# A change to a kernel

A Trainium2 kernel in raw Bass. Each change is traced through the code before it is run; then its result is given, and at the end why.

## The inputs

From the reference program:

~~~python
kernel_name = 'mk_recurrent_d1_jaxref_r8_af17d4'
~~~

The reference program's inputs, by name, type and shape:

~~~text
L0_attn_hidden_states: float32 [16, 512, 128]
L0_attn_past_states: float32 [2, 1, 256, 128]
L0_attn_Wq: float32 [128, 128]
L0_attn_bq: float32 [128]
L0_attn_Wk: float32 [128, 128]
L0_attn_bk: float32 [128]
L0_attn_Wv: float32 [128, 128]
L0_attn_bv: float32 [128]
L0_attn_Wo: float32 [128, 128]
L0_attn_bo: float32 [128]
L0_attn_Wrq: float32 [128, 128]
L0_attn_brq: float32 [128]
L0_attn_Wrk: float32 [128, 128]
L0_attn_brk: float32 [128]
L0_attn_Wrv: float32 [128, 128]
L0_attn_brv: float32 [128]
L0_attn_Wg: float32 [256, 128]
L0_attn_bg: float32 [128]
L0_ffn_w_gate: int32 [384, 128]
L0_ffn_w_up: int32 [384, 128]
L0_ffn_w_down: int32 [128, 384]
~~~

## The kernel

This version passes the check below. Parts that the changes do not touch are left out, as marked.

~~~python
from contextlib import ExitStack
import concourse.bass as bass
from concourse import mybir
F32 = mybir.dt.float32
F32R = mybir.dt.float32r
I32 = mybir.dt.int32
ALU = mybir.AluOpType
ACT = mybir.ActivationFunctionType
AX_X = mybir.AxisListType.X
BATCH = 16
S = 512
H = 128
HEADS = 16
D = H // HEADS
PAST = 2
HIDDEN = 384
NB = HIDDEN // 128
ST = S // 128
SCALE = 1.0 / float(D) ** 0.5
DEQUANT = 0.007874015718698502
EPS = 1e-5
PARTS = 2
LANES = 4
QUERY_HIGH, QUERY_LOW = slice(0, 3, 2), 1
KEY_HIGH, KEY_LOW = slice(0, 2), 2
MAX_LANE = 3
QUAD = 4
STACK = D * LANES
MAXIMA_ORDER = (2, 3, 0, 1)
SCORES_ORDER = (0, 1, 2, 3)
GROUPS = HEADS // QUAD
FIRST_HEAD = [0, 8, 4, 12]
BEATS = GROUPS * ST
TILES = QUAD * BEATS
RING = 3
SECOND_OLDEST = (57, 59)
LAG = 4
PBUF = 4
SLOT = D + 1
def stage(kind, n):
    if kind == "own":
        return n if n in (0, 1, 2) else 2 * n - 2 if n == BATCH - 1 else 2 * n - 1
    return 2 * n + 3 if n in (0, BATCH - 3) else 2 * n + 1 if n == BATCH - 1 else 2 * n + 2
def rq_buffer(i):
    return 2 if i == BATCH - 1 else i % 2
def o_buffer(i):
    return 2 if i in (0, BATCH - 1) else i % 2
def ring():
    order, last = list(range(RING)), {b: b - RING for b in range(RING)}
    banks, before = [], []
    for n in range(TILES):
        bank = order.pop(1 if n in SECOND_OLDEST else 0)
        order.append(bank)
        banks.append(bank)
        before.append(last[bank])
        last[bank] = n
    assert TILES % RING == 1 and order == list(range(RING))
    return banks, before
BANK, BEFORE = ring()
def in_ring(s, n):
    return TILES * s + (BEFORE[n] + 1)
class Slot:
    def __init__(self, probs, maxima, small, pool, sync, stats=None):
        self.probs, self.maxima, self.small = probs, maxima, small
        self.pool, self.sync, self.stats = pool, sync, stats
    def maxima_of(self, b):
        if self.probs is None:
            return (self.maxima, b) if self.maxima and b < BEATS - LAG else None
        if b < LAG:
            return self.probs, BEATS - LAG + b
        return (self.maxima, b - LAG) if self.maxima else None
def odd_slot(i):
    small = {0: ("xnT", i + 1), 1: ("ctx past 3", i - 2), 3: ("q", i + 1), 4: ("k", i + 1),
             5: ("max own 1", i), 6: ("ffn y", i), 7: ("rctxT", i - 2), 9: ("gate", i - 2), 12: ("fin", i - 2),
             13: ("max past 0", i - 1), 14: ("v", i + 1), 15: ("ctx own 0", i)}
    pool = [("rsum", i - 2), ("max own 1", i), ("split q", i + 1), ("split k", i + 1), ("mix", i - 2),
            ("gated", i - 2), ("max past 0", i - 1)]
    sync = [("load x", i + 2), ("max own 1", i), ("store g", i), ("stack q", i + 1), ("stack k", i + 1),
            ("store out", i - 2), ("max past 0", i - 1)]
    return Slot(("own", i), ("past", i - 1), small, pool, sync)
def even_slot(i):
    small = {1: ("ffn gate 0", i + 1), 2: ("ctx own 1", i), 3: ("ctxT", i), 4: ("o", i),
             5: ("max past 1", i - 1), 6: ("ctx past 0", i - 1), 7: ("rq", i), 8: ("ffn up 0", i + 1),
             9: ("ffn gate 1", i + 1), 10: ("ctx past 1", i - 1), 11: ("ffn up 1", i + 1),
             12: ("max own 0", i + 1), 13: ("ffn gate 2", i + 1), 14: ("ctx past 2", i - 1),
             15: ("ffn up 2", i + 1)}
    pool = [("max past 1", i - 1), ("split rq", i), ("max own 0", i + 1), ("xn", i + 2)]
    sync = [("load late", i - 1), ("max past 1", i - 1), ("stack rq", i), ("max own 0", i + 1)]
    return Slot(("past", i - 1), ("own", i + 1), small, pool, sync, stats=(4, i + 2))
def numbered(*tasks):
    return {b: (name, i) for i, beats in tasks for b, name in beats.items()}
def listed(*tasks):
    return [(name, i) for name, i in tasks]
def ffn(*beats):
    return dict(zip(beats, ("ffn gate 0", "ffn up 0", "ffn gate 1", "ffn up 1", "ffn gate 2", "ffn up 2")))
CTX_PAST = {6: "ctx past 0", 10: "ctx past 1", 14: "ctx past 2"}
def first_slots():
    return [
        Slot(None, None,
             numbered((0, {0: "xnT", 1: "q", 2: "k", 3: "v", 4: "past T", 5: "past k"})),
             listed(("xn", 0), ("xn", 1), ("split past", 0)),
             listed(("load x", 1), ("stack q", 0), ("stack k", 0), ("stack past", 0)),
             stats=(5, 1)),
        Slot(None, ("own", 0),
             numbered((0, {0: "past v", **ffn(1, 2, 3, 4, 5, 6), 9: "max own 0", 12: "ffn y"}),
                      (1, {7: "xnT", 8: "q", 10: "k", 11: "v"})),
             listed(("max own 0", 0), ("split q", 1), ("split k", 1), ("xn", 2)),
             listed(("load x", 2), ("max own 0", 0), ("stack q", 1), ("stack k", 1), ("store g", 0)), stats=(8, 2)),
        Slot(("own", 0), ("own", 1),
             numbered((0, {5: "max own 1", 10: "ctx own 0"}),
                      (1, {**ffn(0, 1, 2, 3, 4, 6), 7: "ffn y", 13: "max own 0"}),
                      (2, {8: "xnT", 9: "q", 11: "k", **ffn(12, 14, 15)})),
             listed(("max own 1", 0), ("split q", 2), ("max own 0", 1), ("split k", 2)),
             listed(("load x", 3), ("max own 1", 0), ("store g", 1), ("max own 0", 1), ("stack q", 2), ("stack k", 2))),
# ... lines 115 to 120 left out
        Slot(("own", 2), ("past", 0),
             numbered((0, {13: "max past 0"}), (1, {1: "ctx own 1", 3: "ctxT", 4: "o", 6: "rq"}),
                      (2, {5: "max own 1", 10: "ctx own 0"}), (3, {7: "xnT", 8: "q", 9: "k", 11: "v", **ffn(12, 14)})),
             listed(("max own 1", 2), ("split rq", 1), ("split q", 3), ("max past 0", 0), ("split k", 3)),
             listed(("max own 1", 2), ("stack rq", 1), ("stack q", 3), ("max past 0", 0), ("stack k", 3)),
# ... lines 126 to 137 left out
def last_slots():
    L = BATCH - 1
    a = odd_slot(L - 2)
    a.small.update(numbered((L - 1, dict(zip([b for b in range(BEATS) if b not in a.small and b > 2][-3:], ("ffn gate 0", "ffn up 0", "ffn gate 1"))))))
    a.stats = (8, L)
    return [
        a,
        Slot(("past", L - 3), ("own", L - 1),
             numbered((L - 3, {5: "max past 1", **CTX_PAST}), (L - 2, {1: "ctx own 1", 11: "ctxT", 12: "o", 15: "rq"}),
                      (L - 1, {0: "ffn up 1", 2: "ffn gate 2", 3: "ffn up 2", 13: "max own 0"}),
                      (L, {4: "xnT", 7: "q", 8: "k", 9: "v"})),
             listed(("xn", L), ("max past 1", L - 3), ("split q", L), ("split k", L), ("max own 0", L - 1)),
             listed(("load late", L - 3), ("max past 1", L - 3), ("stack q", L), ("stack k", L), ("max own 0", L - 1))),
# ... lines 151 to 180 left out
FIRST_PAIR = 3
def all_slots():
    steady = []
    for n in range(FIRST_PAIR, BATCH - 3):
        steady += [odd_slot(n), even_slot(n)]
    return first_slots() + steady + last_slots()
def build(nc, x, past, weights, columns, rows, w_gate, w_up, w_down, out):
    with ExitStack() as ctx:
        def sb(name, shape, dt):
            return ctx.enter_context(nc.sbuf_tensor(name, shape, dt))
        def psum(name, shape, dt):
            return ctx.enter_context(nc.psum_tensor(name, shape, dt))
        def sem(name):
            return ctx.enter_context(nc.semaphore(name))
        W = sb("W", [128, 9, H], F32)
# ... lines 196 to 200 left out
        wffn = sb("wffn", [128, 3, HIDDEN], F32)
        ident = sb("ident", [128, 128], F32)
        lane_of = sb("lane_of", [128, D], F32)
        own_ones = sb("own_ones", [128, 1], F32)
# ... lines 205 to 211 left out
        xn = sb("xn", [128, ST, H], F32)
        xnT = sb("xnT", [128, S], F32)
        flat = {n: sb(f"flat_{n}", [128, S], F32) for n in ("q", "k", "rq")}
        parts = {n: sb(f"parts_{n}", [128, LANES, S], F32R) for n in ("q", "k", "rq")}
        stack_q = [sb(f"stack_q{p}", [128, GROUPS, S], F32R) for p in range(2)]
        stack_k = [sb(f"stack_k{p}", [128, GROUPS, S], F32R) for p in range(2)]
        stack_rq = [sb(f"stack_rq{p}", [128, GROUPS, S], F32R) for p in range(2)]
        stack_rq.append(stack_q[BATCH % 2])
        stack_rk = sb("stack_rk", [128, GROUPS, S], F32R)
        values = [sb(f"values{p}", [128, ST, HEADS, 32], F32) for p in range(2)]
        past_values = sb("past_values", [128, ST, HEADS, 32], F32)
        MW = {"own": 1, "past": PAST}
        top = {n: sb(f"top_{n}", [128, 2, QUAD, MW[n], 2, ST], F32) for n in MW}
        top_parts = {n: sb(f"top_parts_{n}", [128, 2, 128], F32R) for n in MW}
        TOPS = {n: QUAD * MW[n] * PARTS * 2 * ST for n in MW}
        MAX_STEP = {n: STACK // (MW[n] * PARTS) for n in MW}
        topT = {n: sb(f"topT_{n}", [TOPS[n], 2, 128], F32R) for n in MW}
        probs = sb("probs", [128, PBUF, QUAD, S], F32)
        U = sb("U", [128, 2, S], F32)
        recip = sb("recip", [128, ST, QUAD, 2], F32)
        ctx_own = sb("ctx_own", [128, ST, H], F32)
        ctx_past = sb("ctx_past", [128, PAST, ST, H], F32)
# ... lines 234 to 239 left out
        both = sb("both", [128, S], F32)
# ... lines 241 to 247 left out
        MX = [psum(f"MX{n}", [128, S], F32) for n in range(RING)]
        SC = [psum(f"SC{n}", [128, S], F32) for n in range(RING)]
        CT = psum("CT", [128, S], F32)
        Z = psum("Z", [128, S], F32)
        Zt = Z[:, :].rearrange("p (s h) -> p s h", s=ST)
        g_d = nc.dram_tensor("g_d", [BATCH, 128, S], F32).ap()
        qk_weights_loaded = sem("qk_weights_loaded")
        rest_loaded = sem("rest_loaded")
        ident_steps = sem("ident_steps")
        minus_half_made = sem("minus_half_made")
        ones_steps = sem("ones_steps")
        lanes_filled = sem("lanes_filled")
        tops_cleared = sem("tops_cleared")
        values_cleared = sem("values_cleared")
        values_ready = sem("values_ready")
        weights_ready = sem("weights_ready")
        half_bg_made = sem("half_bg_made")
        past_split = sem("past_split")
        past_lane_cleared = sem("past_lane_cleared")
        past_stacked = sem("past_stacked")
        x_loaded = sem("x_loaded")
        bn_done = sem("bn_done")
        stats_done = sem("stats_done")
        rstd_steps = sem("rstd_steps")
        xn_made = sem("xn_made")
        filled = {}
        emptied = {}
        TIMES = {"max own": 2, "max past": 2, "ctx own": 2, "ctx past": 4, "ffn gate": NB, "ffn up": NB}
        for n in ("past T", "past k", "past v", "xnT", "q", "k", "v", "max own", "max past", "ctx own", "ctx past",
                  "ctxT", "o", "rq", "rctxT", "gate", "fin", "ffn gate", "ffn up", "ffn y"):
            filled[n] = sem("filled_" + n.replace(" ", "_"))
            emptied[n] = sem("emptied_" + n.replace(" ", "_"))
        tanh_done = {n: sem("tanh_" + n.replace(" ", "_")) for n in ("ffn gate", "ffn y")}
        split_steps = {n: sem(f"split_steps_{n}") for n in ("q", "k", "rq")}
        stacked = {n: sem(f"stacked_{n}") for n in ("q", "k", "rq")}
        max_scored = sem("max_scored")
        max_taken = sem("max_taken")
        scored = sem("scored")
        exp_done = sem("exp_done")
        beats_done = sem("beats_done")
        top_steps = {n: sem(f"top_steps_{n}") for n in MW}
        top_loaded = {n: sem(f"top_loaded_{n}") for n in MW}
        U_filled = {n: sem(f"U_filled_{n}") for n in MW}
        recip_done = {n: sem(f"recip_done_{n}") for n in MW}
        rsum_done = sem("rsum_done")
        mix_done = sem("mix_done")
        gated_steps = sem("gated_steps")
        g_stored = sem("g_stored")
        late_loaded = sem("late_loaded")
        out_stored = sem("out_stored")
        def order(task):
            name, _, n = task.rpartition(" ")
            return (name, int(n)) if n.isdigit() else (task, 0)
        def nth(task, i):
            name, n = order(task)
            return TIMES.get(name, 1) * i + (n + 1)
        def sum_contexts(e, ops, i):
            e.wait_ge(emptied["ctx past"], (4 * i + 4))
            ops.tensor_tensor(ctx_sum[:], ctx_past[:, 0], ctx_past[:, 1], ALU.add).then_inc(rsum_done, 1)
        def mix(e, ops, i):
            e.wait_ge(emptied["rctxT"], (i + 1))
            ops.tensor_tensor(diff[:], rT[:], oT[o_buffer(i)][:], ALU.subtract).then_inc(mix_done, 1)
            ops.tensor_tensor(both[:], rT[:], oT[o_buffer(i)][:], ALU.add).then_inc(mix_done, 1)
        def gate_product(e, ops, i):
            e.wait_ge(mix_done, (2 * i + 2))
            e.wait_ge(emptied["gate"], (i + 1))
            ops.tensor_tensor(diff[:], tanh_g[:], diff[:], ALU.mult).then_inc(gated_steps, 1)
            e.wait_ge(gated_steps, (3 * i + 1))
            ops.tensor_tensor(diff[:], diff[:], both[:], ALU.add).then_inc(gated_steps, 1)
            e.wait_ge(late_loaded, (32 * i + 32))
            e.wait_ge(gated_steps, (3 * i + 2))
            ops.tensor_tensor(diff[:], diff[:], g_late[:], ALU.mult).then_inc(gated_steps, 1)
        UROUNDS = {"own": 2, "past": 4}
        STACKED = 16 * GROUPS
        block = ctx.enter_context(nc.Block())
        @block.sync
        def _(sp):
            def load_x(i):
                if i > 0:
                    sp.wait_ge(xn_made, i)
                src = x[i:i + 1]
                sp.dma_start(x_in[:], src.rearrange("o (s p) f -> p (o s) f", p=128)).then_inc(x_loaded, 16)
            def stack_parts(dst, src, raised):
                for g in range(GROUPS):
                    sp.dma_start(dst[:, g, :].bitcast(F32),
                                 src[g * STACK:(g + 1) * STACK].rearrange("p l s -> p (l s)").bitcast(F32)
                                 ).then_inc(raised, 16)
            def stack_task(name, i, dst, kind):
                if name == "rq" and i == 0:
                    sp.wait_ge(past_lane_cleared, 1)
                elif i == 0:
                    sp.wait_ge(lanes_filled, 2)
                sp.wait_ge(split_steps[name], (2 * i + 2))
                if name == "rq" and rq_buffer(i) == 2:
                    sp.wait_ge(scored, (TILES * (stage("own", i - 1) + 1)))
                elif i - 1 > 0:
                    sp.wait_ge(scored, (TILES * (stage(kind, i - 2) + 1)))
                stack_parts(dst, parts[name], stacked[name])
            def top_task(kind, half, i):
                sp.wait_ge(emptied[f"max {kind}"], (2 * i + (half + 1)))
                dst = stack_q[i % 2] if kind == "own" else stack_rq[rq_buffer(i)]
                sp.dma_start(dst[MAX_LANE::MAX_STEP[kind], half * 2:half * 2 + 2, :].rearrange("p a b -> p (a b)").bitcast(F32),
                             topT[kind][:, half, :].bitcast(F32)).then_inc(top_loaded[kind], 16)
            def task(name, i):
                p = i % 2
# ... lines 353 to 360 left out
                elif name == "stack past":
                    sp.wait_ge(past_split, 2)
                    sp.wait_ge(lanes_filled, 3)
                    stack_parts(stack_rk, parts["rq"], past_stacked)
                elif name.startswith("max"):
                    _, kind, half = name.split()
# ... lines 367 to 387 left out
            sp.dma_start(cols[:], columns).then_inc(qk_weights_loaded, 16)
            sp.dma_start(W[:, 2:, :], weights[:, 2:, :]).then_inc(rest_loaded, 16)
            sp.dma_start(brows[:], rows).then_inc(rest_loaded, 16)
            sp.dma_start(wint[:, 0, :], w_gate).then_inc(rest_loaded, 16)
            sp.dma_start(wint[:, 1, :], w_up).then_inc(rest_loaded, 16)
            sp.dma_start(wint[:, 2, :], w_down).then_inc(rest_loaded, 16)
            sp.dma_start(x_late[:], past.rearrange("(s p) f -> p s f", p=128)).then_inc(rest_loaded, 16)
            for slot in all_slots():
                for name, i in slot.sync:
                    task(name, i)
            sp.wait_ge(out_stored, 16 * BATCH)
            sp.wait_ge(g_stored, 16 * BATCH)
        @block.tensor
        def _(pe):
            def free_Z(before):
                if before:
                    name, i = before
                    pe.wait_ge(emptied[order(name)[0]], nth(name, i))
            def transposes(dst, src):
                for st in range(ST):
                    last = nc.tensor.transpose(dst[:, st * 128:(st + 1) * 128], src[:, st, :], ident[:])
                return last
            def small_task(name, i, before):
                kind, n = order(name)
                done = filled[kind]
                first = i == 0
                if kind == "past k" or kind == "past v":
                    pe.wait_ge(emptied["past T"], 1)
                elif kind == "q" and first:
                    pe.wait_ge(qk_weights_loaded, 32)
                elif kind == "v" and first:
                    pe.wait_ge(rest_loaded, 96)
                elif kind == "ffn gate" and first:
                    pe.wait_ge(weights_ready, 3)
                elif kind == "xnT" and first:
                    pe.wait_ge(ident_steps, 2)
                if kind == "xnT":
                    pe.wait_ge(xn_made, (i + 1))
                elif kind in ("q", "k", "v"):
                    pe.wait_ge(emptied["xnT"], (i + 1))
                elif kind in ("max own", "max past"):
                    pe.wait_ge(top_steps[kind[4:]], (4 * i + 2 * (n + 1)))
# ... lines 430 to 443 left out
                elif kind == "ffn gate":
                    pe.wait_ge(emptied["xnT"], (i + 1))
                elif kind == "ffn up":
                    pe.wait_ge(emptied["ffn gate"], nth("ffn gate %d" % n, i))
# ... lines 448 to 452 left out
                elif kind == "past k":
                    last = nc.tensor.matmul(Z[:], Wrk, rT[:], start=True, stop=True)
                elif kind == "past v":
                    for st in range(ST):
                        last = nc.tensor.matmul(Z[:, st * H:(st + 1) * H], rT[:, st * 128:(st + 1) * 128], Wrv,
                                                start=True, stop=True)
                elif kind == "xnT":
                    last = transposes(Z, xn)
                elif kind == "q":
                    last = nc.tensor.matmul(Z[:], Wq, xnT[:], start=True, stop=True)
                elif kind == "k":
                    last = nc.tensor.matmul(Z[:], Wk, xnT[:], start=True, stop=True)
                elif kind == "v":
                    for st in range(ST):
                        last = nc.tensor.matmul(Z[:, st * H:(st + 1) * H], xnT[:, st * 128:(st + 1) * 128], Wv,
                                                start=True, stop=True)
                elif kind in ("max own", "max past"):
                    k2 = kind[4:]
                    last = nc.tensor.transpose(
                        Z[:, 0:128], top_parts[k2][:, n, :].bitcast(F32), ident[:])
                elif kind in ("ctx own", "ctx past"):
                    src = U[:, n % 2, :].rearrange("p (s q) -> p s q", s=ST)
# ... lines 475 to 477 left out
                elif kind == "o":
                    last = nc.tensor.matmul(Z[:], Wo, ctxT[:], start=True, stop=True)
                elif kind == "rq":
                    last = nc.tensor.matmul(Z[:], Wrq, oT[o_buffer(i)][:], start=True, stop=True)
                elif kind == "rctxT":
                    last = transposes(Z, ctx_sum)
                elif kind == "gate":
                    nc.tensor.matmul(Z[:], Wg_own, oT[o_buffer(i)][:], start=True, stop=False)
                    last = nc.tensor.matmul(Z[:], Wg_past, rT[:], start=False, stop=True)
                elif kind == "fin":
                    last = transposes(Z, diff[:].rearrange("p (s q) -> p s q", s=ST))
                elif kind == "ffn gate":
                    last = nc.tensor.matmul(Z[:], wffn[:, 0, n * 128:(n + 1) * 128], xnT[:], start=True, stop=True)
                elif kind == "ffn up":
                    last = nc.tensor.matmul(Z[:], wffn[:, 1, n * 128:(n + 1) * 128], xnT[:], start=True, stop=True)
                elif kind == "ffn y":
                    for b in range(NB):
                        last = nc.tensor.matmul(Z[:], wffn[:, 2, b * 128:(b + 1) * 128], hT[:, b, :],
                                                start=(b == 0), stop=(b == NB - 1))
                last.then_inc(done, 1)
            def maxima_tile(kind, i, s, beat, j):
                group, st = divmod(beat, ST)
                u = MAXIMA_ORDER[j]
                n, rows = QUAD * beat + j, slice(STACK * u, STACK * u + STACK)
                qs, ks = (stack_q[i % 2], stack_k[i % 2]) if kind == "own" else (stack_rq[rq_buffer(i)], stack_rk)
                if n == 0:
                    if kind == "own":
                        pe.wait_ge(stacked["q"], (STACKED * (i + 1)))
                        pe.wait_ge(stacked["k"], (STACKED * (i + 1)))
                    else:
                        pe.wait_ge(stacked["rq"], (STACKED * (i + 1)))
                        if i == 0:
                            pe.wait_ge(past_stacked, STACKED)
                if in_ring(s, n) > 0:
                    pe.wait_ge(max_taken, in_ring(s, n))
                nc.tensor.matmul(MX[BANK[n]][:], qs[rows, group, st * 128:(st + 1) * 128],
                                 ks[rows, group, :], start=True, stop=True).then_inc(max_scored, 1)
            def score_tile(kind, i, s, beat, j):
                group, st = divmod(beat, ST)
                u = SCORES_ORDER[j]
                n, rows = QUAD * beat + j, slice(STACK * u, STACK * u + STACK)
                qs, ks = (stack_q[i % 2], stack_k[i % 2]) if kind == "own" else (stack_rq[rq_buffer(i)], stack_rk)
                if n == 0:
                    pe.wait_ge(top_loaded[kind], (32 * i + 16))
                if n == TILES // 2:
                    pe.wait_ge(top_loaded[kind], (32 * i + 32))
                if in_ring(s, n) > 0:
                    pe.wait_ge(exp_done, in_ring(s, n))
                nc.tensor.matmul(SC[BANK[n]][:], ks[rows, group, st * 128:(st + 1) * 128],
                                 qs[rows, group, :], start=True, stop=True).then_inc(scored, 1)
            def weigh_values(kind, i, s, beat, U_before):
                group, st = divmod(beat, ST)
                vals = values[i % 2] if kind == "own" else past_values
                per = ST * GROUPS // UROUNDS[kind]
                pe.wait_ge(exp_done, (TILES * s + 4 * (beat + 1)))
                if beat == 0 and kind == "own":
                    pe.wait_ge(emptied["v"], (i + 1))
                if beat == 0 and kind == "past" and i == 0:
                    pe.wait_ge(emptied["past v"], 1)
                if beat % per == 0 and U_before:
                    k0, v0 = U_before
                    pe.wait_ge(U_filled[k0], v0)
                for u in range(QUAD):
                    last = nc.tensor.matmul(CT[32 * u:32 * u + 32, :], vals[:, st, FIRST_HEAD[group] + u, :],
                                            probs[:, beat % PBUF, u, :], start=(beat % per == 0),
                                            stop=(beat % per == per - 1), skip_group_check=True)
                last.then_inc(beats_done, 1)
            def run(slots, before, pending, U_before):
                for slot in slots:
                    E = slot.probs
                    for b in range(BEATS):
                        M = slot.maxima_of(b)
                        for j in range(QUAD):
                            if M:
                                maxima_tile(*M[0], stage(*M[0]), M[1], j)
                            if E:
                                score_tile(*E, stage(*E), b, j)
                            if j == 1 and pending:
                                kind, i, beat = pending
                                weigh_values(kind, i, stage(kind, i), beat, U_before)
                                per = BEATS // UROUNDS[kind]
                                if beat % per == per - 1:
                                    U_before = (kind, UROUNDS[kind] * i + (beat // per + 1))
                        if b in slot.small:
                            name, i = slot.small[b]
                            small_task(name, i, before)
                            before = (name, i)
                        pending = (*E, b) if E else None
                return before, pending, U_before
            run(all_slots(), None, None, None)
        @block.scalar
        def _(act):
            def probabilities(kind, i, s, beat, j):
                n, u = QUAD * beat + j, SCORES_ORDER[j]
                act.wait_ge(scored, (TILES * s + (n + 1)))
                if j == 0 and BEATS * s + (beat - PBUF + 1) > 0:
                    act.wait_ge(beats_done, (BEATS * s + (beat - PBUF + 1)))
                nc.scalar.activation(probs[:, beat % PBUF, u, :], SC[BANK[n]][:], ACT.Exp,
                                     scale=SCALE).then_inc(exp_done, 1)
            def take_contexts(kind, i, s, beat):
                n = beat // (BEATS // UROUNDS[kind])
                act.wait_ge(beats_done, (BEATS * s + (beat + 1)))
                nc.scalar.activation(U[:, n % 2, :], CT[:], ACT.Copy).then_inc(U_filled[kind], 1)
            def small_task(name, i):
                kind, n = order(name)
                p = i % 2
                if kind in ("v", "past v", "ctx own", "ctx past", "fin", "ffn up"):
                    return
                act.wait_ge(filled[kind], nth(name, i))
                if kind == "past T":
                    nc.scalar.activation(rT[:], Z[:], ACT.Copy).then_inc(emptied[kind], 1)
                elif kind == "past k":
                    nc.scalar.activation(flat["rq"][:], Z[:], ACT.Identity, bias=brk).then_inc(emptied[kind], 1)
                elif kind == "xnT":
                    nc.scalar.activation(xnT[:], Z[:], ACT.Copy).then_inc(emptied[kind], 1)
                elif kind in ("q", "k", "rq"):
                    if i > 0:
                        act.wait_ge(split_steps[kind], (2 * i))
                    elif kind == "rq":
                        act.wait_ge(past_split, 2)
                    nc.scalar.activation(flat[kind][:], Z[:], ACT.Identity,
                                         bias={"q": bq, "k": bk, "rq": brq}[kind]).then_inc(emptied[kind], 1)
                elif kind in ("max own", "max past"):
                    nc.scalar.activation(topT[kind[4:]][:, n, :], Z[0:TOPS[kind[4:]], 0:128],
                                         ACT.Copy).then_inc(emptied[kind], 1)
                elif kind == "ctxT":
                    nc.scalar.activation(ctxT[:], Z[:], ACT.Copy).then_inc(emptied[kind], 1)
                elif kind == "o":
                    nc.scalar.activation(oT[o_buffer(i)][:], Z[:], ACT.Identity, bias=bo).then_inc(emptied[kind], 1)
                elif kind == "rctxT":
                    nc.scalar.activation(rT[:], Z[:], ACT.Copy, scale=1.0 / PAST).then_inc(emptied[kind], 1)
                elif kind == "gate":
                    nc.scalar.activation(tanh_g[:], Z[:], ACT.Tanh, bias=half_bg[:], scale=0.5).then_inc(emptied[kind], 1)
                elif kind in ("ffn gate", "ffn y"):
                    nc.scalar.activation(tanh_f[:], Z[:], ACT.Tanh, scale=0.5).then_inc(tanh_done[kind], 1)
            def run(slots, pending):
                for slot in slots:
                    E = slot.probs
                    for b in range(BEATS):
                        if E:
                            for j in (0, 1):
                                probabilities(*E, stage(*E), b, j)
                        if pending:
                            kind, i, beat = pending
                            per = BEATS // UROUNDS[kind]
                            if beat % per == per - 1:
                                take_contexts(kind, i, stage(kind, i), beat)
                        if E:
                            for j in (2, 3):
                                probabilities(*E, stage(*E), b, j)
                        if b in slot.small:
                            small_task(*slot.small[b])
                        pending = (*E, b) if E else None
            act.wait_ge(qk_weights_loaded, 32)
            nc.scalar.activation(half_bg[:], bg, ACT.Copy, scale=0.5).then_inc(half_bg_made, 1)
# ... lines 633 to 635 left out
        def _(dve):
            def take_maxima(kind, i, s, beat, j):
                group, st = divmod(beat, ST)
                u = MAXIMA_ORDER[j]
                n, (half, c) = QUAD * beat + j, divmod(group, 2)
                if n % (TILES // 2) == 0 and i > 0:
                    dve.wait_ge(top_steps[kind], (4 * i - (2 if n == 0 else 0)))
                dve.wait_ge(max_scored, (TILES * s + (n + 1)))
                nc.vector.tensor_reduce(top[kind][:, half, u, :, c, st],
                                        MX[BANK[n]][:].rearrange("p (w k) -> p w k", w=MW[kind]),
                                        AX_X, ALU.max, negate=True).then_inc(max_taken, 1)
            def small_task(name, i):
                kind, n = order(name)
# ... lines 649 to 672 left out
                elif kind in ("ctx own", "ctx past"):
                    k2 = kind[4:]
                    dve.wait_ge(filled[kind], nth(name, i))
                    if k2 == "past" and n == 0 and i > 0:
                        dve.wait_ge(rsum_done, i)
                    zc = Z[:].rearrange("p (s q c) -> p s q c", s=ST, q=QUAD)
                    nc.vector.reciprocal(recip[:], zc[:, :, :, D:D + SLOT + 1:SLOT]).then_inc(recip_done[k2], 1)
                    dve.wait_ge(recip_done[k2], nth(name, i))
                    for a in range(2):
                        if k2 == "own":
                            c0 = (FIRST_HEAD[2 * n + a]) * D
                            dst = ctx_own[:, :, c0:c0 + QUAD * D]
                        else:
                            c0 = FIRST_HEAD[n] * D
                            dst = ctx_past[:, a, :, c0:c0 + QUAD * D]
                        last = nc.vector.tensor_tensor(dst.rearrange("p s (q d) -> p s q d", d=D),
                                                       zc[:, :, :, SLOT * a:SLOT * a + D],
                                                       recip[:, :, :, a:a + 1].to_broadcast([128, ST, QUAD, D]), ALU.mult)
                    last.then_inc(emptied[kind], 1)
                    if name == "ctx past 3" and last_sequence:
                        sum_contexts(dve, nc.vector, i)
                elif kind == "rctxT" and last_sequence:
                    mix(dve, nc.vector, i)
                elif kind == "gate" and last_sequence:
                    gate_product(dve, nc.vector, i)
                elif kind == "fin":
# ... lines 699 to 715 left out
            def statistics(i):
                dve.wait_ge(x_loaded, (16 * i + 16))
                for st in range(ST):
                    last = nc.vector.bn_stats(bn[:, st, :], x_in[:, st, :])
                last.then_inc(bn_done, 1)
                dve.wait_ge(bn_done, (i + 1))
                if i > 0:
                    dve.wait_ge(xn_made, i)
                for st in range(ST):
                    last = nc.vector.bn_aggr(mean_var[:, st, :], bn[:, st, :])
                last.then_inc(stats_done, 1)
            def run(slots, late):
                for slot in slots:
                    for b in range(BEATS):
                        M = slot.maxima_of(b)
                        if M:
                            for j in (0, 1):
                                take_maxima(*M[0], stage(*M[0]), M[1], j)
                        if slot.stats and slot.stats[0] == b:
                            statistics(slot.stats[1])
                        if late:
                            small_task(*late)
                        if M:
                            for j in (2, 3):
                                take_maxima(*M[0], stage(*M[0]), M[1], j)
                        late = slot.small.get(b)
                return late
            nc.vector.memset(top_parts["own"][:].bitcast(F32), 0.0).then_inc(tops_cleared, 1)
            nc.vector.memset(parts["q"][:, MAX_LANE, :].bitcast(F32), 0.0).then_inc(lanes_filled, 1)
            dve.wait_ge(ident_steps, 2)
            nc.vector.tensor_reduce(lane_of[:], ident[:].rearrange("p (j d) -> p d j", d=D), AX_X, ALU.add).then_inc(ones_steps, 1)
            dve.wait_ge(ones_steps, 1)
            nc.vector.tensor_tensor(own_ones[:], lane_of[:, 0:1], lane_of[:, 4:5], ALU.add).then_inc(ones_steps, 1)
# ... lines 749 to 751 left out
            nc.vector.tensor_copy(parts["rq"][:, MAX_LANE, :].rearrange("p (w k) -> p w k", w=PAST),
                                  past_ones[:].rearrange("p (w o) -> p w o", o=1).to_broadcast([128, PAST, S // PAST])
                                  ).then_inc(lanes_filled, 1)
            statistics(0)
            dve.wait_ge(rstd_steps, 2)
            for st in range(ST):
                last = nc.vector.tensor_scalar(xn[:, st, :], x_in[:, st, :], mean_var[:, st, 0:1],
                                               rstd[:, st:st + 1], ALU.subtract, ALU.mult)
            last.then_inc(xn_made, 1)
            dve.wait_ge(rest_loaded, 96)
            for n in range(2):
# ... lines 763 to 773 left out
        def _(pool):
            def split(src, dst, high, low, raised, base):
                nc.gpsimd.tensor_copy(dst[:, high, :], src[:].rearrange("p (o s) -> p o s", o=1).to_broadcast([128, 2, S])
                                      ).then_inc(raised, 1)
                pool.wait_ge(raised, (base + 1))
                nc.gpsimd.tensor_tensor(dst[:, low, :], src[:], dst[:, 0, :].bitcast(F32), ALU.subtract).then_inc(raised, 1)
            def top_split(kind, half, i):
                s = stage(kind, i)
                src = top[kind][:, half].rearrange("p u w c t -> p (u w) (c t)")
                dst = top_parts[kind][:, half, 0:TOPS[kind]].rearrange("p (m j r) -> p m j r", j=PARTS, r=2 * ST)
                if i == 0 and kind == "own" and half == 0:
                    pool.wait_ge(tops_cleared, 1)
                if i > 0:
                    pool.wait_ge(filled[f"max {kind}"], (2 * i + (half - 1)))
                pool.wait_ge(max_taken, (TILES * s + TILES // 2 * (half + 1)))
                nc.gpsimd.tensor_copy(dst[:, :, 0, :], src).then_inc(top_steps[kind], 1)
                pool.wait_ge(top_steps[kind], (4 * i + (2 * half + 1)))
                nc.gpsimd.tensor_tensor(dst[:, :, 1, :], src, dst[:, :, 0, :].bitcast(F32), ALU.subtract).then_inc(top_steps[kind], 1)
            def value_operands():
                for v in (values[0], values[1], past_values):
                    nc.gpsimd.memset(v[:], 0.0).then_inc(values_cleared, 1)
                pool.wait_ge(values_cleared, 3)
                for a in range(2):
                    for v in (values[0], values[1]):
                        nc.gpsimd.memset(v[:, :, 8 * a:8 * a + 8, SLOT * a + D:SLOT * a + D + 1], 1.0).then_inc(values_ready, 1)
                    nc.gpsimd.memset(past_values[:, 2 * a:2 * a + 2, :, SLOT * a + D:SLOT * a + D + 1], 1.0).then_inc(values_ready, 1)
            def task(name, i):
                if name.startswith("max"):
                    _, kind, half = name.split()
                    top_split(kind, int(half), i)
                elif name == "split past":
                    pool.wait_ge(emptied["past k"], 1)
                    split(flat["rq"], parts["rq"], KEY_HIGH, KEY_LOW, past_split, 0)
                elif name.startswith("split"):
                    n = name.split()[1]
                    if i > 0:
                        pool.wait_ge(stacked[n], (STACKED * i))
                    elif n == "rq":
                        pool.wait_ge(past_stacked, STACKED)
                        nc.gpsimd.memset(parts["rq"][:, MAX_LANE, :].bitcast(F32), 0.0).then_inc(past_lane_cleared, 1)
                    pool.wait_ge(emptied[n], (i + 1))
                    split(flat[n], parts[n], *((KEY_HIGH, KEY_LOW) if n == "k" else (QUERY_HIGH, QUERY_LOW)),
                          split_steps[n], 2 * i)
                elif name == "xn":
                    pool.wait_ge(stats_done, (i + 1))
                    nc.gpsimd.tensor_scalar(var_eps[:], mean_var[:, :, 1], EPS, None, ALU.add).then_inc(rstd_steps, 1)
                    pool.wait_ge(rstd_steps, (2 * i + 1))
                    nc.gpsimd.tensor_tensor(rstd[:], var_eps[:], minus_half[:], ALU.pow).then_inc(rstd_steps, 1)
                    if i == 0:
                        value_operands()
                        return
                    if i > 0:
                        pool.wait_ge(filled["xnT"], i)
                    pool.wait_ge(rstd_steps, (2 * i + 2))
                    for st in range(ST):
                        last = nc.gpsimd.tensor_scalar(xn[:, st, :], x_in[:, st, :], mean_var[:, st, 0:1],
                                                       rstd[:, st:st + 1], ALU.subtract, ALU.mult)
                    last.then_inc(xn_made, 1)
                elif name == "rsum":
                    sum_contexts(pool, nc.gpsimd, i)
                elif name == "mix":
                    mix(pool, nc.gpsimd, i)
                elif name == "gated":
                    gate_product(pool, nc.gpsimd, i)
            nc.gpsimd.memset(ident[:], 0.0).then_inc(ident_steps, 1)
            nc.gpsimd.memset(minus_half[:], -0.5).then_inc(minus_half_made, 1)
            pool.wait_ge(ident_steps, 1)
            nc.gpsimd.affine_select(out=ident[:], in_=ident[:], compare_op=ALU.not_equal, fill=1.0, base=0,
                                    pattern=[[-1, 128]], channel_multiplier=1).then_inc(ident_steps, 1)
            pool.wait_ge(minus_half_made, 1)
            for slot in all_slots():
                for name, i in slot.pool:
                    task(name, i)
    return nc
def kernel(**inputs):
# ... lines 849 to 853 left out
    for head in FIRST_HEAD:
        order.extend(range(head * D, (head + QUAD) * D))
    order = np.array(order)
    gate = a["attn_Wg"]
# ... lines 858 to 868 left out
    nc = bacc.Bacc("TRN2", target_bir_lowering=False, num_devices=1)
    nc.disable_value_cache = True
    args = [nc.dram_tensor(n, v.shape, mybir.dt.from_np(v.dtype), kind="ExternalInput").ap() for n, v in arrays.items()]
    out = nc.dram_tensor("out", (BATCH, S, H), F32, kind="ExternalOutput").ap()
# ... lines 873 to 876 left out
~~~

## The check

Each version is built for the chip and then run in the instruction-level simulator with its race detector on. The run must end, and the outputs must be finite and agree with the reference within bounds. A version can fail by a data race, a semaphore race, a deadlock, NaN or inf, wrong values, a read of memory that it has not written, or a refusal by the build. The simulator fills memory that was never written with NaN and refuses most reads of bytes that still belong to an earlier tile.

## Change 1, to the kernel above

~~~diff
--- before.py
+++ after.py
@@ -264,7 +264,7 @@
         half_bg_made = sem("half_bg_made")
         past_split = sem("past_split")
         past_lane_cleared = sem("past_lane_cleared")
-        past_stacked = sem("past_stacked")
+        past_stacked = [sem(f"past_stacked_{g}") for g in range(GROUPS)]
         x_loaded = sem("x_loaded")
         bn_done = sem("bn_done")
         stats_done = sem("stats_done")
@@ -279,7 +279,7 @@
             emptied[n] = sem("emptied_" + n.replace(" ", "_"))
         tanh_done = {n: sem("tanh_" + n.replace(" ", "_")) for n in ("ffn gate", "ffn y")}
         split_steps = {n: sem(f"split_steps_{n}") for n in ("q", "k", "rq")}
-        stacked = {n: sem(f"stacked_{n}") for n in ("q", "k", "rq")}
+        stacked = {n: [sem(f"stacked_{n}_{g}") for g in range(GROUPS)] for n in ("q", "k", "rq")}
         max_scored = sem("max_scored")
         max_taken = sem("max_taken")
         scored = sem("scored")
@@ -318,7 +318,6 @@
             e.wait_ge(gated_steps, (3 * i + 2))
             ops.tensor_tensor(diff[:], diff[:], g_late[:], ALU.mult).then_inc(gated_steps, 1)
         UROUNDS = {"own": 2, "past": 4}
-        STACKED = 16 * GROUPS
         block = ctx.enter_context(nc.Block())
         @block.sync
         def _(sp):
@@ -331,7 +330,7 @@
                 for g in range(GROUPS):
                     sp.dma_start(dst[:, g, :].bitcast(F32),
                                  src[g * STACK:(g + 1) * STACK].rearrange("p l s -> p (l s)").bitcast(F32)
-                                 ).then_inc(raised, 16)
+                                 ).then_inc(raised[g], 16)
             def stack_task(name, i, dst, kind):
                 if name == "rq" and i == 0:
                     sp.wait_ge(past_lane_cleared, 1)
@@ -403,6 +402,9 @@
                 if before:
                     name, i = before
                     pe.wait_ge(emptied[order(name)[0]], nth(name, i))
+            def keep_busy(n):
+                for _ in range(n):
+                    nc.tensor.matmul(CT[:, 0:128], ident[:], ident[:], start=True, stop=True)
             def transposes(dst, src):
                 for st in range(ST):
                     last = nc.tensor.transpose(dst[:, st * 128:(st + 1) * 128], src[:, st, :], ident[:])
@@ -500,14 +502,11 @@
                 u = MAXIMA_ORDER[j]
                 n, rows = QUAD * beat + j, slice(STACK * u, STACK * u + STACK)
                 qs, ks = (stack_q[i % 2], stack_k[i % 2]) if kind == "own" else (stack_rq[rq_buffer(i)], stack_rk)
-                if n == 0:
-                    if kind == "own":
-                        pe.wait_ge(stacked["q"], (STACKED * (i + 1)))
-                        pe.wait_ge(stacked["k"], (STACKED * (i + 1)))
-                    else:
-                        pe.wait_ge(stacked["rq"], (STACKED * (i + 1)))
-                        if i == 0:
-                            pe.wait_ge(past_stacked, STACKED)
+                if n % (QUAD * ST) == 0:
+                    for name in ("q", "k") if kind == "own" else ("rq",):
+                        pe.wait_ge(stacked[name][group], 16 * (i + 1))
+                    if kind == "past" and i == 0:
+                        pe.wait_ge(past_stacked[group], 16)
                 if in_ring(s, n) > 0:
                     pe.wait_ge(max_taken, in_ring(s, n))
                 nc.tensor.matmul(MX[BANK[n]][:], qs[rows, group, st * 128:(st + 1) * 128],
@@ -552,6 +551,8 @@
                                 maxima_tile(*M[0], stage(*M[0]), M[1], j)
                             if E:
                                 score_tile(*E, stage(*E), b, j)
+                            if j == 1 and M and not E:
+                                keep_busy(2)
                             if j == 1 and pending:
                                 kind, i, beat = pending
                                 weigh_values(kind, i, stage(kind, i), beat, U_before)
@@ -562,8 +563,13 @@
                             name, i = slot.small[b]
                             small_task(name, i, before)
                             before = (name, i)
+                        if not E:
+                            keep_busy(AFTER.get(slot.small[b][0], 2) if b in slot.small and not M else 0 if b in slot.small else 2)
                         pending = (*E, b) if E else None
                 return before, pending, U_before
+            pe.wait_ge(ident_steps, 2)
+            keep_busy(18)
+            AFTER = {"xnT": 2, "q": 2, "k": 2, "v": 4, "past T": 2, "past k": 8, "ffn y": 0}
             run(all_slots(), None, None, None)
         @block.scalar
         def _(act):
@@ -790,6 +796,7 @@
                 pool.wait_ge(top_steps[kind], (4 * i + (2 * half + 1)))
                 nc.gpsimd.tensor_tensor(dst[:, :, 1, :], src, dst[:, :, 0, :].bitcast(F32), ALU.subtract).then_inc(top_steps[kind], 1)
             def value_operands():
+                pool.wait_ge(xn_made, 1)
                 for v in (values[0], values[1], past_values):
                     nc.gpsimd.memset(v[:], 0.0).then_inc(values_cleared, 1)
                 pool.wait_ge(values_cleared, 3)
@@ -807,9 +814,11 @@
                 elif name.startswith("split"):
                     n = name.split()[1]
                     if i > 0:
-                        pool.wait_ge(stacked[n], (STACKED * i))
+                        for g in range(GROUPS):
+                            pool.wait_ge(stacked[n][g], 16 * i)
                     elif n == "rq":
-                        pool.wait_ge(past_stacked, STACKED)
+                        for g in range(GROUPS):
+                            pool.wait_ge(past_stacked[g], 16)
                         nc.gpsimd.memset(parts["rq"][:, MAX_LANE, :].bitcast(F32), 0.0).then_inc(past_lane_cleared, 1)
                     pool.wait_ge(emptied[n], (i + 1))
                     split(flat[n], parts[n], *((KEY_HIGH, KEY_LOW) if n == "k" else (QUERY_HIGH, QUERY_LOW)),
~~~

### Trace

1. The diff, hunk by hunk.
- `past_stacked` becomes four semaphores, and `stacked` becomes 3 x 4.
- `STACKED` goes.
- `stack_parts` raises `raised[g]`.
- `keep_busy(n)` is new: fp32 matmuls of `ident` by `ident` into `CT[:, 0:128]`, in the one PSUM tile that `weigh_values` writes and `take_contexts` reads.
- `maxima_tile` waits per group, at n = 0, 16, 32, 48.
- `run` on the tensor queue gains two `keep_busy` sites, both only where `E` is empty. A wait on `ident_steps`, `keep_busy(18)` and the table `AFTER` come before it.
- `value_operands` first waits `xn_made` 1.
- The pool's `split` waits now cover each group.

2. Semaphore supply. The change adds 3 + 9 = 12. The printed list has about 19 single ones, 40 for filled/emptied, and some 27 more. That is near 100, against 256 per NeuronCore.

3. Per-group increments. `stack_parts(dst, parts[name], stacked[name])` passes a list of four, and g runs 0..3. The "stack past" call passes `past_stacked`, also a list. Each DMA adds 16 to its own semaphore, so group g holds 16(i+1) once sequence i has landed. Can the DMAs of i and i+1 both be in flight on one semaphore? "stack q" of i+1 waits `split_steps["q"]` at 2(i+1)+2. The split of i+1 waits all four `stacked["q"][g]` at 16(i+1) first. At most one DMA per semaphore is in flight, so no partial fill can meet a wait.

4. Group arithmetic in `maxima_tile`. QUAD * ST = 16 and n = 4*beat + j, so n % 16 == 0 picks beats 0, 4, 8, 12 with j = 0, which are groups 0, 1, 2, 3. For i = 0, own: group 0 waits q and k at 16, and beat 4 waits group 1. For i = 7 the value is 128, and for i = 15 it is 256. The past branch waits `rq[group]`, plus `past_stacked[group]` at i = 0. Each group's matmuls read only `qs[rows, group]` and `ks[rows, group]`, so every read is covered.

5. Does anything rely on all four groups having landed at n == 0? For its operands `score_tile` waits only `top_loaded`: 32i+16 at n = 0 and 32i+32 at n = 32. Half 0 of the maxima load follows `emptied[max]`, that follows the top split, and that waits `max_taken` at 64s + 32. So tiles 0..31 were computed, and the tensor queue had waited groups 0 and 1. Half 1 gives groups 2 and 3 by the same chain at 64s + 64. The top DMA writes `half * 2:half * 2 + 2` in lane 3, bytes that the stack DMAs of those same two groups write too. Those DMAs have landed by then, so the write-after-write is ordered.

6. Reuse of `parts`. The pool waits all four groups at 16i before rewriting `parts[n]`. The memset of lane 3 of `parts["rq"]` waits four `past_stacked` at 16. These match the removed waits.

7. `value_operands` waiting `xn_made` 1. Could this be a cycle? The vector engine raises it after `statistics(0)` and `rstd_steps` 2. The pool issues both `rstd` steps before calling `value_operands`. `statistics(0)` needs `x_loaded` 16, which has no pool dependency. The earlier vector wait is `ident_steps` 2, raised by the pool at the very start. The vector work that follows `xn_made` no longer matters for this wait. Lines 749 to 751 are left out. The next `xn_made` increment is the pool's own, later in its stream, so value 1 has one source. No cycle appears.

8. `keep_busy` legality and first data. lhsT and rhs are fp32 [128, 128] in SBUF, and the output is 128 fp32 columns of one bank. `pe.wait_ge(ident_steps, 2)` precedes the first use, and 2 is reached only after `affine_select`. `ident` is not rewritten in printed lines. `AFTER` is bound before `run(...)` is called, so the closure finds it.

9. `keep_busy` at the front. Slots 0 and 1 have no probs. Slot 0: beat 0 "xnT" gives 2, beat 5 "past k" gives 8, beats 6..15 give 2 each. Slot 1: M exists for b < 12, so j == 1 adds 2, and after the beat the count is 0 where a small task sits. At b = 12 "ffn y" gives 0, and 13..15 give 2. No scalar read of CT exists yet. The first `weigh_values` is in slot 2 at b = 1, beat 0, with `start=True` on each of the four quadrants. By the Trainium skill's PSUM page, that clears the bank's written-bits there and overwrites, so the filler vanishes. Both writers are on TensorE, whose matmuls complete in program order. All share one row tile (K = 128), so the page's row-tile warning does not apply.

10. Slots in the middle. Stages 0..31 each need a slot with probs; past 15 is stage 31, own 15 is 28. In the printed slots probs is set from slot 2 on. With E set, neither site fires, so an open accumulation (beats 1..7 own, 1..3 past) is not touched there.

11. The tail. Beat 15 of past 15 must be weighed by a later slot, whose probs is then None. At b = 0, j = 1, `weigh_values` finishes with stop. With M empty the j-site is silent, so nothing lands inside the open group. After j = 3 comes `small_task` if beat 0 has one, then `keep_busy(2)`. Meanwhile the scalar engine runs `nc.scalar.activation(U[:, n % 2, :], CT[:], ACT.Copy)`, ordered after `beats_done`. What holds the filler behind that read? Only a tensor wait on `U_filled` between them. `weigh_values` has one at round starts, but no round follows. The other is in `small_task` for "ctx past 3", which transposes U and so must wait on its filling; lines 430 to 443, with that wait, are left out.

12. Which beat of the final slot carries "ctx past 3" decides step 11. At beat 0 the filler follows the U wait and is ordered. At beat 1 or later, `keep_busy(2)` after beat 0 would write CT while ScalarE reads it, a data race in one bank. That slot lies in left-out lines 151 to 180. The printed front slots pack dependent tasks from beat 0. In the drained slot "ctx past 3" is the head of the chain to "rctxT", "gate" and "fin", with U as its only fresh input. Beat 0 is the natural place, but the line is not seen.

13. After that point in the tail, CT has no readers, so remaining fillers are harmless. Fillers between small tasks touch CT only, never Z.

14. Weighing. The group semaphores and the front fillers are closed by printed lines; the pool wait rests in part on left-out ones. The riskiest new access is the filler's write to CT after beat 0 of the drained slot. The `U_filled` wait of "ctx past 3" closes it if that task sits at beat 0. The forecast is a pass, with a data race on CT as the one real alternative.

Verdict before the run: it passes the check (chance of passing: 70 in 100).

### Result

The version failed with a data race.

~~~text
PsumBankConflict: PSUM bank conflict (core 0): Activation READ(CT) and the earlier PE WRITE(CT) both use PSUM bank 6, partitions 0-31, and nothing orders them: the earlier instruction is PE instruction #7237 and engine Activation is only synchronized with PE instructions through #7235.
Prior Instruction I-13719 :  PE Matmult out=[dt.float32@CT_set:[[512, 128], [1, 128]]] in=[dt.float32@ident_set:[[128, 128], [1, 128]], dt.float32@ident_set:[[128, 128], [1, 128]]] start_tensor_calc=True stop_tensor_calc=True tile_size=(128, 128) tile_position=(0, 0) 
Current Instruction I-19130 : ACT Activation wait:S[beats_done]>=512 out=[dt.float32@U_set+512:[[1024, 128], [1, 512]]] in=[dt.float32@CT_set:[[512, 128], [1, 512]], 0, 1, 0] func=ActivationFunctionType.Copy  update:S[U_filled_past]++1
~~~

## Trying a fix

Steps 11 and 12 found it. ScalarE's wait `beats_done` >= 512 is 16 x 31 + 16, the last read of past 15. It orders TensorE through #7235; filler #7237 writes CT beyond it. Likely "ctx past 3" is later than beat 0, so the filler needs its own `U_filled` wait.

~~~diff
--- before.py
+++ after.py
@@ -565,4 +565,6 @@
                             before = (name, i)
                         if not E:
+                            if U_before:
+                                pe.wait_ge(U_filled[U_before[0]], U_before[1])
                             keep_busy(AFTER.get(slot.small[b][0], 2) if b in slot.small and not M else 0 if b in slot.small else 2)
                         pending = (*E, b) if E else None
~~~

At beat 0 of the drained slot `U_before` is ("past", 64), and the 64th increment comes with the end of the CT read. ScalarE reaches that read without later TensorE work, so no cycle is expected. In the front slots `U_before` is empty and nothing changes. The remaining risk is a left-out slot with maxima but no scores behind an open round, or a second fault that this race hid. Chance of passing: 88 in 100.

The patched version passed the check.

The run confirms that a `U_filled` wait before the after-beat fillers cures the race; that "ctx past 3" sits later than beat 0 stays a guess at left-out lines. The patched version was not run on a chip. All fillers stay, but in the drained slot TensorE's queue no longer runs on beside that ScalarE copy. The fillers at j == 1 got no such wait. At beat 0 of a slot with maxima, no scores and a pending beat they would write into a sum that is still open, and a wait on `U_filled` would not cure that; at later beats of such a slot they follow the wait after beat 0.

## Why change 1 failed

`beats_done` orders the weighing before the copy; it does not order the copy before later TensorE writes to CT. That second order needs a TensorE wait that follows the copy, such as one on `U_filled`. Before the change only `weigh_values` wrote CT, and it waits `U_filled` at the start of each round once there is a `U_before`. After the last round no write followed.

A chip would be harmed (not run). The Trainium skill's PSUM page says that a TensorE write and a ScalarE read in one bank and quadrant at once raise `PSUM_COLLISION` with wrong reads. A filler that lands before the read would also replace 128 columns of the last contexts with identity products.

The trace in hindsight. Step 12 went wrong. Step 11 had reached the exact pair, the filler against the ScalarE copy of CT, and had asked for the wait between them. Step 12 then leaned on "ctx past 3" at beat 0 and called that "the natural place".

The printed schedules point the other way. `odd_slot` has `1: ("ctx past 3", i - 2)`, and the last "own" context task sits at beat 1 or 2: `1: "ctx own 1"` in printed first and last slots, and `2: ("ctx own 1", i)` in `even_slot`. No printed context task sits at beat 0. The pending beat is only weighed at j == 1 of beat 0, so a later beat lets ScalarE fill U meanwhile. An empty beat 0, or any task there that does not wait for U, leaves the filler unordered. Step 14 therefore rested the pass on one unverified placement. The patched version no longer depends on it, since its fillers carry their own wait.

Steps 3 to 6, 9 and 10 hold on the group semaphores, the pool waits and the front fillers.

To carry over. When filler matmuls are added into a PSUM bank that another engine reads, check the slots where the pipeline drains as well as those where it fills: after the last real write, find the wait that puts the reader before the next filler.
